# A change to a kernel

A Trainium2 kernel in raw Bass. Each change is traced through the code before it is run; then its result is given, and at the end why.

## The inputs

From the reference program:

~~~python
kernel_name = 'mk_metaformer_d2_conv_nchw96_r2_6967a9'
~~~

The reference program's inputs, by name, type and shape:

~~~text
x: float32 [4, 48, 64, 64]
L0_conv_in_w: float32 [96, 48]
L0_conv_in_b: float32 [96]
L0_conv_dw_w: float32 [96, 1, 3, 3]
L0_conv_dw_b: float32 [96]
L0_conv_x_proj_weight: float32 [4, 5, 96]
L0_conv_dt_projs_weight: float32 [4, 96, 3]
L0_conv_dt_projs_bias: float32 [4, 96]
L0_conv_A_logs: float32 [384, 1]
L0_conv_Ds: float32 [384]
L0_conv_ln_w: float32 [96]
L0_conv_ln_b: float32 [96]
L0_conv_out_w: float32 [48, 96]
L0_conv_out_b: float32 [48]
L0_ffn_W1: float32 [192, 48]
L0_ffn_b1: float32 [192]
L0_ffn_W2: float32 [48, 192]
L0_ffn_b2: float32 [48]
L1_conv_in_proj_w: float32 [192, 48]
L1_conv_conv2d_w: float32 [96, 1, 3, 3]
L1_conv_m_in_proj_w: float32 [192, 96]
L1_conv_m_conv1d_w: float32 [96, 1, 3]
L1_conv_m_conv1d_b: float32 [96]
L1_conv_m_x_proj_w: float32 [38, 96]
L1_conv_m_dt_proj_w: float32 [96, 6]
L1_conv_m_dt_proj_b: float32 [96]
L1_conv_m_A_log: float32 [96, 16]
L1_conv_m_D: float32 [96]
L1_conv_m_out_proj_w: float32 [96, 96]
L1_conv_out_proj_w: float32 [48, 96]
L1_ffn_W1: float32 [192, 48]
L1_ffn_b1: float32 [192]
L1_ffn_W2: float32 [48, 192]
L1_ffn_b2: float32 [48]
~~~

## The kernel

This version passes the check below. Parts that the changes do not touch are left out, as marked.

~~~python
from contextlib import ExitStack
import concourse.bass as bass
from concourse import mybir
F32 = mybir.dt.float32
BF16 = mybir.dt.bfloat16
F16 = mybir.dt.float16
F8 = mybir.dt.float8e5
ALU = mybir.AluOpType
ACT = mybir.ActivationFunctionType
B, C, H, W = 4, 48, 64, 64
T = H * W
DI = 96
K4 = 4
# ... lines 14 to 16 left out
P = 128
J = DI // 32
ROWS = 8
CH = ROWS * W
NCH = T // CH
TC = 1024
NTC = T // TC
EPS5, EPS6 = 0, 1
CIN = 113
LOG_EXP_SET, LOG_SET, SILU_SET = "natural_log_exp_and_others", "natural_log", "silu_and_others"
UNITS = NCH * B
SLOTS = 4
CS = 256
NCS = T // CS
LEAD = 4
def done(i):
    return i + 1 + LEAD
def freed(i, slots=2):
    return i + 1 - slots + LEAD
# ... lines 36 to 39 left out
def lead(eng, *sems):
    for sem in sems:
        eng.sem_inc(sem, LEAD)
# ... lines 43 to 47 left out
    def sb(self, name, shape, dtype=F32):
        return self.scope.enter_context(self.nc.sbuf_tensor(name, shape, dtype))
    def ps(self, name, shape, dtype=F32):
        return self.scope.enter_context(self.nc.psum_tensor(name, shape, dtype))
    def sem(self, name):
        handle = self.nc.alloc_semaphore(name=name)
        self.sems.append(handle)
        return handle
class Weights:
    def __init__(self, nc, m, D, G, ps, ps_dt, ps_low):
        self.nc, self.D, self.G, self.ps_dt, self.ps_low = nc, D, G, ps_dt, ps_low
# ... lines 59 to 64 left out
        self.ones = m.sb("ones", [DI, P])
# ... lines 66 to 70 left out
        self.dtw = m.sb("dtw", [B * R0 + 1, J * K4 * P])
        self.dt_parts = [m.sb(f"dt_part{i}", [B * R0 + 1, J * K4 * P], BF16) for i in range(3)]
        self.zero, self.one = m.sb("zero", [C + 1, B * W]), m.sb("one", [B, T])
        self.ps = ps
        (self.consts, self.loaded, self.filled, self.bias_mm, self.cast, self.made, self.split, self.alog_exp, self.stored,
         self.shaped, self.early_loaded, self.conv_made) = (
            m.sem(f"w_{n}") for n in ("consts", "loaded", "filled", "bias_mm", "cast", "made", "split", "alog_exp", "stored",
# ... lines 78 to 84 stand in the diff
        self.loads += [(self.raw[:], D["pack_raw"]), (self.raw33[:], D["pack_33"])]
        dtb = views("pack_33", D["pack_33"])["l1_dtw"][32:33, :, 0:32]
        self.loads += [(G["gate64"][64:64 + C, :], D["pack_c"])]
        self.loads += [(G["wdt"][DI:DI + 1, 0:DI].rearrange("o (j d) -> o j d", j=J), dtb)]
# ... lines 89 to 94 stand in the diff
            act.dma_start(self.xp6[:, j, :], self.D["l1_xdt"][0:32, j, 0:R1].rearrange("d r -> r d"),
                          allow_slow_non_contiguous=True).then_inc(self.loaded, 16)
    def act_alog(self, act):
        act.wait_ge(self.loaded, 16 * (len(self.loads) + J))
        for n in range(4):
            rows = slice(32 * n, 32 * n + 32)
            self.nc.scalar.activation(self.G["a1"][rows], self.R["l1_alog"][rows, :, n::4], ACT.Exp).then_inc(self.alog_exp, 1)
        self.nc.scalar.activation(self.G["ln1"][:], self.G["eps"][:, 2:3], ACT.Ln).then_inc(self.alog_exp, 1)
    def sp_first(self, sp):
        for dst, src in self.first:
            sp.dma_start(dst, src).then_inc(self.consts, 16)
    def sp_border(self, sp):
        sp.wait_ge(self.filled, 2)
        xpad = self.D["xpad"]
# ... lines 109 to 111 left out
        sp.dma_start(xpad[:, C, 1:H + 1, :].rearrange("b r w -> b (r w)"), self.one[:]).then_inc(self.stored, 16)
    def sp_store(self, sp):
        sp.wait_ge(self.split, 5)
        for i in range(3):
            sp.dma_start(self.D["dtw0"][i], self.dt_parts[i][:]).then_inc(self.stored, 16)
        sp.wait_ge(self.stored, 16 * 6)
        sp.nop(nofuse=True)
# ... lines 119 to 130 left out
    def pool_shape(self, pool):
        nc, G, R, n = self.nc, self.G, self.R, 0
        pool.wait_ge(self.split, 5)
        pool.wait_ge(self.early_loaded, 16 * len(self.early))
        nc.gpsimd.memset(self.ones[:], 1.0).then_inc(self.shaped, 1)
# ... lines 136 to 143 left out
        for j in range(J):
            rows = slice(32 * j, 32 * j + 32)
# ... lines 146 to 150 left out
                nc.gpsimd.tensor_copy(G["wdt"][rows, DI + at:DI + at + NS].rearrange("p (g i) -> p g i", g=2),
                                      xbc[:, first:first + 2, :]).then_inc(self.shaped, 1)
            nc.gpsimd.tensor_copy(G["seld"][rows, :], R["ident"][rows, rows]).then_inc(self.shaped, 1)
        pool.wait_ge(self.shaped, 18)
        rows = slice(DI, P)
# ... lines 156 to 158 left out
    def pe_bias(self, pe):
        pe.wait_ge(self.loaded, 16 * (len(self.loads) + J))
        for j in range(J):
            last = self.nc.tensor.matmul(self.ps, self.out0[:, j, 0, :], self.lnb[:, j:j + 1],
                                         start=(j == 0), stop=(j == J - 1))
        last.then_inc(self.bias_mm, 1)
        self.nc.tensor.matmul(self.ps_dt, self.xp6[:].rearrange("r j d -> r (j d)"), self.dt1[0:R1, :, 0:32], start=True,
                              stop=True).then_inc(self.bias_mm, 1)
        pe.wait_ge(self.shaped, 4)
        for k in range(3):
            self.nc.tensor.matmul(self.ps_low[0:CIN, k, 0:DI], self.ones[:, 0:CIN], self.diag[:, k, :], start=True,
                                  stop=True).then_inc(self.bias_mm, 1)
# ... lines 171 to 175 left out
    def dve_make(self, dve):
        nc, G, made, cast = self.nc, self.G, self.made, self.cast
        dve.wait_ge(self.loaded, 16 * (len(self.loads) + J))
        for j in range(J):
            nc.vector.tensor_scalar(G["out0"][:, j], self.out0[:, j], self.lnw[:, j:j + 1], None, ALU.mult).then_inc(made, 1)
        dve.wait_ge(self.bias_mm, 5)
        nc.vector.tensor_copy(G["wdt"][0:DI, 0:DI], self.ps_dt).then_inc(made, 1)
        for rows, k in ((slice(0, 64), 1), (slice(64, CIN), 2)):
            nc.vector.tensor_tensor(G["low1"][rows], self.in_w[1][rows], self.ps_low[rows, k, 0:DI], ALU.mult).then_inc(made, 1)
        nc.vector.tensor_tensor(G["left1"][:], self.in_w[1][0:C + 1], self.ps_low[0:C + 1, 0, 0:DI], ALU.mult).then_inc(made, 1)
        nc.vector.tensor_tensor(G["out0_bias"][:], self.ps, self.outb[:], ALU.add).then_inc(made, 1)
        for i in range(2):
            nc.vector.tensor_copy(G[f"w1_{i}"][:], self.wf[i][0][:], saturate=False).then_inc(made, 1)
            nc.vector.tensor_copy(G[f"w2_{i}"][:], self.wf[i][1][:], saturate=False).then_inc(made, 1)
            nc.vector.tensor_copy(self.b8[i][0][:], self.wf[i][2][:], saturate=False).then_inc(cast, 1)
            nc.vector.tensor_copy(self.b8[i][1][:], self.wf[i][3][:], saturate=False).then_inc(cast, 1)
        dve.wait_ge(cast, 4)
        for i in range(2):
            nc.vector.tensor_copy(G[f"b1_{i}"][:], self.b8[i][0][:]).then_inc(made, 1)
            nc.vector.tensor_copy(G[f"b2_{i}"][:], self.b8[i][1][:]).then_inc(made, 1)
        dve.wait_ge(self.alog_exp, 5)
        nc.vector.tensor_scalar(G["ln1"][:], G["ln1"][:], -1.0, None, ALU.mult).then_inc(made, 1)
        nc.vector.tensor_scalar(G["a1"][:], G["a1"][:], -1.0, None, ALU.mult).then_inc(made, 1)
class Norm:
    def __init__(self, nc, m, G, tag, eps, q, sq, rs):
        self.nc, self.G, self.eps, self.q, self.sq, self.rs = nc, G, eps, q, sq, rs
        self.centred, self.squared, self.var, self.log, self.rstd = (
            m.sem(f"{tag}_{x}") for x in ("centred", "squared", "var", "log", "rstd"))
    def pe_centre(self, src, s):
        for p in range(2):
            last = self.nc.tensor.matmul(self.q[s][:, p, :], self.G["cmat"][:], src[:, p, :], start=True, stop=True)
# ... lines 207 to 210 left out
    def pe_var(self, pe, i, s):
        pe.wait_ge(self.squared, i + 1)
        for p in range(2):
            last = self.nc.tensor.matmul(self.q[s][:, 2 + p, :], self.G["omat"][:], self.sq[s][:, p, :],
# ... lines 215 to 230 left out
class Ffn:
    def __init__(self, nc, m, G, layer, q, sq, rs):
        self.nc, self.G, self.layer, self.q = nc, G, layer, q
# ... lines 234 to 239 left out
        self.x_ready, self.biased, self.hid8, self.out_mm, self.out16, self.outb, self.done = (
            m.sem(f"f{layer}_{x}") for x in ("x_ready", "biased", "hid8", "out_mm", "out16", "outb", "done"))
    def dve_quantise(self, dve, i, s):
        self.norm.dve_scale(dve, i, s, self.x8[s][:]).then_inc(self.x_ready, 1)
    def pe_hidden(self, pe, i, s, p):
# ... lines 245 to 249 left out
        pe.nop(nofuse=True)
        for u in range(4):
            last = self.nc.tensor.matmul(self.q[s][0:DI, u, :], w1[:, u, :], self.x8[s][:, p, :],
# ... lines 253 to 274 left out
        dve.nop(nofuse=True)
        self.nc.vector.tensor_copy(self.h8[s][:], self.h16[s][:], saturate=False).then_inc(self.hid8, 1)
    def pe_out(self, pe, i, s):
        w2 = self.G[f"w2_{self.layer}"]
        pe.wait_ge(self.hid8, i + 1)
        pe.nop(nofuse=True)
        for p in range(2):
            for hf in range(2):
                for bl in range(2):
                    rows, u = slice(64 * bl, 64 * bl + 64), 2 * bl + hf
                    last = self.nc.tensor.matmul(self.q[s][rows, p, :], w2[:, u, rows], self.h8[s][:, 4 * p + u, :],
# ... lines 286 to 298 left out
def load_x(sp, tile, src, i, sem, size=CH):
    for bl in range(2):
        sp.dma_start(tile[64 * bl:64 * bl + C, :, :], src[bl::2, :, tokens(i, size)].rearrange("p c t -> c p t")).then_inc(sem, 16)
def store_x(sp, dst, tile, i, sem, size=CH):
    for bl in range(2):
        sp.dma_start(dst[bl::2, :, tokens(i, size)].rearrange("p c t -> c p t"), tile[64 * bl:64 * bl + C, :, :]).then_inc(sem, 16)
def store_xn(sp, xpad, tile, i, sem, size=CH):
    rows = size // W
# ... lines 307 to 309 left out
def load_dense(sp, tile, src, i, sem, size=CH):
    sp.dma_start(tile, src[:, :, tokens(i, size)].rearrange("b d t -> d b t")).then_inc(sem, 16)
def store_dense(sp, dst, tile, i, sem, size=CH):
    sp.dma_start(dst[:, :, tokens(i, size)].rearrange("b d t -> d b t"), tile[:]).then_inc(sem, 16)
def load_pack(sp, tile, src, i, sem, size=CH):
    sp.dma_start(tile[:], src[:, :, tokens(i, size)].rearrange("j p t -> p j t")).then_inc(sem, 16)
def store_pack(sp, dst, tile, i, sem, size=CH):
    sp.dma_start(dst[:, :, tokens(i, size)].rearrange("j p t -> p j t"), tile[:]).then_inc(sem, 16)
def load_unpacked(sp, tile, src, i, sem, size=CH):
# ... lines 319 to 321 left out
def store_unpacked(sp, dst, tile, i, sem, size=CH):
# ... lines 323 to 325 left out
def in_flight(eng, *stages, slots=SLOTS, chunks=NCS):
    def steps(i0, first, exists):
# ... lines 328 to 335 left out
def stages_of(chain, slots=SLOTS, **stages):
    turn = sum(chain.values()) / slots
    start, place = 0, {"load": (slots, 0.5 * turn)}
    for name, length in chain.items():
        place[name] = (slots - 1 - int(start // turn), start % turn)
# ... lines 341 to 350 left out
def over_pairs(eng, n, back, step):
    def run(i0, parts, first=False, last=False):
        for mth in parts:
            def at(d):
                c, part = divmod(mth + d, n)
# ... lines 356 to 361 left out
def take(*stages):
    def step(at):
        for d, stage in stages:
            if at(-d) is not None:
                stage(*at(-d))
    return step
class Conv:
    def __init__(self, nc, m, tag, pairs, inner, taps, cv, q, q1):
        self.nc, self.pairs, self.inner, self.taps, self.cv, self.q, self.q1 = nc, pairs, inner, taps, cv, q, q1
        self.low, self.acc = ([m.sb(f"{tag}_{n}{r}", [DI, CH]) for r in range(2)] for n in ("low", "acc"))
        self.inner_mm, self.low_out, self.pair_mm, self.tap, self.tapped = (
            m.sem(f"{tag}_{n}") for n in ("inner_mm", "low_out", "pair_mm", "tap", "tapped"))
    def lead_pe(self, pe):
# ... lines 375 to 385 stand in the diff
        for tap in (1, 0, 2):
            o, i = COLUMNS[tap]
            last = self.nc.tensor.matmul(out[:, :, o], self.pairs[:, tap, :], src[:, :, i], start=(tap == 1), stop=(tap == 2))
        last.then_inc(self.pair_mm, 1)
    def copy_low(self, act, b, u):
        act.wait_ge(self.inner_mm, done(u))
        act.wait_ge(self.tapped, freed(u))
        self.nc.scalar.activation(self.low[b % 2][:], self.q1[b % 2][:], ACT.Identity).then_inc(self.low_out, 1)
    def add_taps(self, dve, b, u):
        r = b % 2
        dve.wait_ge(self.low_out, done(u))
        dve.wait_ge(self.pair_mm, done(u))
        acc, low, q = (t[:].rearrange("d (r w) -> d r w", w=W) for t in (self.acc[r], self.low[r], self.q[r]))
        for k, tap in enumerate((1, 0, 2)):
            o, i = COLUMNS[tap]
            if k:
                dve.wait_ge(self.tap, 2 * u + k + LEAD)
            before = acc if k else q
            self.nc.vector.scalar_tensor_tensor(acc[:, :, o], low[:, :, i], self.taps[:, tap:tap + 1], before[:, :, o],
                                                ALU.mult, ALU.add).then_inc(self.tap if k < 2 else self.tapped, 1)
COLUMNS = ((slice(1, W), slice(0, W - 1)), (slice(0, W), slice(0, W)), (slice(0, W - 1), slice(1, W)))
# ... lines 407 to 415 stand in the diff
        x, xn, sq, rs = ([m.sb(f"n_{n}{s}", [P, 2, CS]) for s in range(SLOTS)] for n in ("x", "xn", "sq", "rs"))
        cv = [m.sb(f"a_cv{s}", [P, B, (ROWS + 2) * W]) for s in range(2)]
        z = [m.sb(f"a_z{s}", [DI, B, CH]) for s in range(2)]
        bc = [m.sb(f"a_bc{s}", [DI, 3, CH], BF16) for s in range(2)]
        rest = [m.sb(f"a_rest{s}", [DI, CH]) for s in range(2)]
        qn = [m.ps(f"n_q{s}", [P, 4, CS]) for s in range(SLOTS)]
        def bank(s, half):
            return qn[s][0:DI, 2 * half:2 * half + 2, :].rearrange("d a t -> d (a t)")
        q = [bank(3, r) for r in range(2)]
        norm = Norm(nc, m, G, "n", EPS6, qn, sq, rs)
        zeroed, ready, act_z, proj, hi, left, mid, lo = (
# ... lines 427 to 435 stand in the diff
            return n % SLOTS if n < AHEAD else 0
        def norm_at(u):
            i, b = u // B, u % B
            n = 2 * i + AHEAD + b // 2
            return n if b % 2 == 0 and 0 <= u < UNITS and n < NCS else None
        @block.gpsimd
        def _(pool):
            for s in range(SLOTS):
                nc.gpsimd.memset(x[s][:], 0.0).then_inc(zeroed, 1)
            weights.pool_fill(pool)
            for s in range(2):
                nc.gpsimd.memset(cv[s][:], 0.0).then_inc(zeroed, 1)
# ... lines 448 to 450 left out
        def _(sp):
            weights.sp_first(sp)
            sp.wait_ge(zeroed, SLOTS)
            def load(n):
                if n >= NCS:
                    return
                s = n % SLOTS
                if n >= SLOTS:
                    sp.wait_ge(norm.centred, done(n - SLOTS))
                load_x(sp, x[s], D["x"], n, x_loaded[s], CS)
            def store(n):
                if n >= NCS:
                    return
                sp.wait_ge(ready, n + 1)
                store_xn(sp, D["xpad"], xn[n % SLOTS], n, xn_stored[n % SLOTS], CS)
                load(n + SLOTS)
            def load_rows(i):
                s = i % 2
                if i == 0:
                    sp.wait_ge(zeroed, SLOTS + 2)
                    sp.wait_ge(weights.stored, 16 * 3)
                if i >= 2:
                    sp.wait_ge(conv.pair_mm, done(B * (i - 2) + B - 1))
# ... lines 474 to 502 left out
            for s in range(2):
                sp.wait_ge(stored[s], (NCH // 2) * nst)
        @block.tensor
        def _(pe):
            conv.lead_pe(pe)
            lead(pe, proj, norm.centred)
            pe.wait_ge(weights.consts, 16 * len(weights.first))
            def centre(n):
                pe.wait_ge(x_loaded[n % SLOTS], 32 * (n // SLOTS + 1))
                if n >= SLOTS:
                    pe.wait_ge(ready, n if n > SLOTS else 1)
# ... lines 514 to 516 left out
            def convolve(u):
                i, b = u // B, u % B
                if u == 0:
                    pe.wait_ge(ready, SLOTS)
                    pe.wait_ge(weights.conv_made, 2)
# ... lines 522 to 524 left out
            def project(u):
                i, b = u // B, u % B
                s = i % 2
                if b == 0:
                    pe.wait_ge(left, freed(i))
                pe.wait_ge(act_z, done(u))
                last = nc.tensor.matmul(q[s], G["l0_xproj"][:, b, :], z[s][:, b, :], start=(b == 0), stop=(b == B - 1))
                if b == B - 1:
                    last.then_inc(proj, 1)
# ... lines 534 to 538 left out
            for u in range(UNITS + 2):
                if u < UNITS:
                    convolve(u)
                if u >= 2:
                    project(u - 2)
                if norm_at(u) is not None:
# ... lines 545 to 553 stand in the diff
            lead(act, conv.low_out, act_z, hi, mid)
            weights.act_load(act)
            act.wait_ge(weights.consts, 16 * len(weights.first))
            def silu(u):
# ... lines 558 to 561 left out
                act.wait_ge(conv.tapped, done(u))
                nc.scalar.activation(z[s][:, b, :], conv.acc[b % 2][:], ACT.Silu, bias=G["l0_dwb"][:, 0:1]).then_inc(act_z, 1)
            def split_hi(i):
# ... lines 565 to 567 left out
                nc.scalar.activation(bc[i % 2][:, 0, :], q[i % 2], ACT.Identity).then_inc(hi, 1)
            def split_mid(i):
                act.wait_ge(left, done(i))
                nc.scalar.activation(bc[i % 2][:, 1, :], rest[i % 2][:], ACT.Identity).then_inc(mid, 1)
            for n in range(AHEAD + 1):
                if n < AHEAD:
# ... lines 574 to 579 stand in the diff
                if u < UNITS:
                    conv.copy_low(act, u % B, u)
                if 1 <= u <= UNITS:
# ... lines 583 to 586 left out
                    split_mid((u - 4) // B)
                if norm_at(u) is not None:
                    norm.act_square(act, norm_at(u), 0)
# ... lines 590 to 598 stand in the diff
            lead(dve, left, lo)
            def scale(n):
                if n >= SLOTS:
                    dve.wait_ge(xn_stored[n % SLOTS], 32 * (n // SLOTS))
                norm.dve_scale(dve, n, slot(n), xn[n % SLOTS][:]).then_inc(ready, 1)
            def taps(u):
                dve.wait_ge(act_z, freed(u))
                conv.add_taps(dve, u % B, u)
            def split_left(i):
                s = i % 2
                dve.wait_ge(hi, done(i))
                nc.vector.tensor_tensor(rest[s][:], q[s], bc[s][:, 0, :], ALU.subtract).then_inc(left, 1)
# ... lines 611 to 614 left out
            for n in range(AHEAD):
                scale(n)
            weights.dve_conv(dve)
            for u in range(UNITS + 4):
                if norm_at(u - 2) is not None:
                    scale(norm_at(u - 2))
                if u < UNITS:
                    taps(u)
                if u >= 3 and (u - 3) % B == B - 1:
# ... lines 624 to 643 stand in the diff
        q_a = [m.ps(f"b_qa{s}", [P, TC]) for s in range(2)]
        (bc_loaded, w_loaded, a_loaded, z_loaded, y_begun, a_exp, a_ready, d_ready, dt_mm, b_mm, c_mm, absd, expd,
         lnd, delta, da_ready, u_ready, driven, scanned, read, added, merged, y_stored) = (
            m.sem(f"b_{n}") for n in (
                "bc_loaded", "w_loaded", "a_loaded", "z_loaded", "y_begun", "a_exp", "a_ready", "d_ready",
                "dt_mm", "b_mm", "c_mm", "absd", "expd", "lnd", "delta", "da_ready", "u_ready", "driven", "scanned",
                "read", "added", "merged", "y_stored"))
        order = [(1, 1, 0), (3, 1, 1), (0, 0, 0), (2, 0, 1)]
        steps = [(k, col, back, NTC - 1 - c if back else c, c == 0) for k, col, back in order for c in range(NTC)]
        n = len(steps)
        dt_loaded = [m.sem(f"b_dt_loaded{k}") for k in range(K4)]
        nw = 16 * (len(W_PARTS) + 1)
        block = scope.enter_context(nc.Block())
        def seen(tile, col, piece, parts=1, part=0):
            size = T // NTC // parts
            start = piece * (T // NTC) + part * size
# ... lines 660 to 665 stand in the diff
            return 2 * i + v + 1 + LEAD
        def in_order(back):
            return ((0, 1), (1, 0)) if back else ((0, 0), (1, 1))
        def adds_done(j, st):
            return (n - NTC) * j + max(0, st + 1 - NTC) + LEAD
# ... lines 671 to 718 stand in the diff
        def _(pe):
            lead(pe, dt_mm, b_mm, c_mm)
            def dt_of(j, st):
# ... lines 722 to 741 stand in the diff
                        if st < n:
                            spread(j, st, o, q_b, 0, driven, b_mm)
                        if st > 0:
                            spread(j, st - 1, o, q_c, K4, read, c_mm)
                    if st + 2 < n:
                        dt_of(j, st + 2)
                    elif more and st < n:
                        dt_of(j + 1, st + 2 - n)
# ... lines 750 to 756 stand in the diff
        def _(act):
# ... lines 758 to 781 stand in the diff
                        act.wait_ge(delta, freed(i))
                        nc.scalar.activation(sp_l[s][:], q_dt[:], ACT.Abs).then_inc(absd, 1)
                        act.wait_ge(absd, done(i))
                        nc.scalar.activation(sp_l[s][:], sp_l[s][:], ACT.Exp, scale=-1.0).then_inc(expd, 1)
                        act.wait_ge(expd, done(i))
# ... lines 787 to 797 stand in the diff
            def delta_of(i, s):
                dve.wait_ge(lnd, done(i))
                dve.wait_ge(da_ready, freed(i))
                dve.wait_ge(u_ready, freed(i))
                nc.vector.scalar_tensor_tensor(dl[s][:], q_dt[:], 0.0, sp_l[s][:], ALU.max, ALU.add).then_inc(delta, 1)
            def drive(i, s, o, v):
                part = slice(v * CH, v * CH + CH)
                dve.wait_ge(u_ready, done(i))
                dve.wait_ge(b_mm, half(i, o))
                nc.vector.tensor_tensor(u[s][:, part], u[s][:, part], q_b[:], ALU.mult).then_inc(driven, 1)
            def scan(i, s, back, first):
                way = slice(None, None, -1) if back else slice(None)
                dve.wait_ge(driven, half(i, 1))
                dve.wait_ge(da_ready, done(i))
# ... lines 812 to 814 left out
                nc.vector.tensor_tensor_scan(h[s][:, way], q_a[s][:, way], u[s][:, way], carried,
                                             ALU.mult, ALU.add).then_inc(scanned, 1)
            def times_c(j, st, o):
                i, s, piece = j * n + st, st % 2, steps[st][3]
                v = in_order(steps[st][2])[o][1]
                part = slice(v * CH, v * CH + CH)
                dve.wait_ge(scanned, done(i))
                dve.wait_ge(c_mm, half(i, o))
                if st < NTC:
                    dve.wait_ge(merged, NTC * j + LEAD)
                    at = piece * TC + v * CH
                    nc.vector.tensor_tensor(ycol[:, at:at + CH], h[s][:, part], q_c[:], ALU.mult).then_inc(read, 1)
                else:
# ... lines 828 to 837 stand in the diff
                        drive(i, s, o, v)
                        if st > 0:
                            times_c(j, st - 1, o)
                        if o == 0 and (st + 1 < n or more):
                            delta_of(i + 1, 1 - s)
# ... lines 843 to 864 stand in the diff
                        i, s = j * n + st, st % 2
                        k, col, back, piece, first = steps[st]
# ... lines 867 to 880 stand in the diff
def back0_phase(nc, D, G, sems):
    with ExitStack() as scope:
        m = Mem(nc, scope, sems)
# ... lines 884 to 898 left out
        def _(pool):
# ... lines 900 to 902 left out
            def add_three(src, s, i, half, whole):
                nc.gpsimd.tensor_tensor(ys[s][:], src[s][:, 0, :], src[s][:, 1, :], ALU.add).then_inc(half, 1)
                pool.wait_ge(half, done(i))
                nc.gpsimd.tensor_tensor(ys[s][:], ys[s][:], src[s][:, 2, :], ALU.add).then_inc(whole, 1)
            def y_sum(pool, i, s):
                pool.wait_ge(loaded[s], dma_done(i, s, 48, SLOTS))
                pool.wait_ge(var, freed(i, SLOTS))
# ... lines 910 to 915 left out
        def _(sp):
# ... lines 917 to 920 left out
            def load(sp, i, s):
                sp.wait_ge(x1, freed(i, SLOTS))
                sp.nop(nofuse=True)
                load_x(sp, xin[s], D["x"], i, loaded[s], CS)
                load_pack(sp, y[s], D["y0"], i, loaded[s], CS)
            def store(sp, i, s):
                sp.wait_ge(ffn.done, done(i))
                sp.nop(nofuse=True)
                store_x(sp, D["x2"], x[s], i, stored[s], CS)
# ... lines 930 to 940 left out
        def _(pe):
# ... lines 942 to 949 left out
            def project(pe, i, s):
                pe.wait_ge(normed, done(i))
                for j in range(J):
                    for p in range(2):
                        rows = slice(64 * p, 64 * p + 64)
                        last = nc.tensor.matmul(q[s][:, 1 + 2 * p, :], G["out0"][rows, j, p, :], y[s][rows, j, :],
# ... lines 956 to 1007 left out
def mid1_phase(nc, D, G, sems):
    with ExitStack() as scope:
# ... lines 1010 to 1026 left out
        q_a = m.ps("m_qa", [P, J, CH])
# ... lines 1028 to 1037 left out
        cv_loaded, gt_stored, dldu_stored, dlb_loaded, bt_loaded, y_stored = (
# ... lines 1039 to 1049 left out
        def steps(k):
# ... lines 1051 to 1198 left out
                    nc.tensor.matmul(out[:, :, o], G["conv1"][:, tap, :], src[:, :, i], start=(tap == 1), stop=False)
# ... lines 1200 to 1236 left out
                nc.tensor.matmul(q_g[:], G["wdt"][:], xm[v % 4][:], start=True, stop=True).then_inc(dt_mm, 1)
# ... lines 1238 to 1277 left out
        def _(act):
# ... lines 1279 to 1318 left out
            def taps(v):
# ... lines 1320 to 1326 left out
                for k in range(3):
                    nc.scalar.activation(tp[k][:], u1[v % HIST][:, k:k + CH], ACT.Identity,
                                         scale=G["l1_c1w"][:, k:k + 1]).then_inc(taps_out, 1)
# ... lines 1330 to 1359 left out
            def decay(k):
# ... lines 1361 to 1365 left out
                for j in range(J):
                    if k >= 1:
                        act.wait_ge(scanned, 3 * (k - 1) + j + 1)
                    nc.scalar.activation(q_a[:, j, :], dlb[u % 2][:, j, :], ACT.Exp,
                                         scale=G["a1"][:, j, n:n + 1]).then_inc(da, 1)
# ... lines 1371 to 1433 left out
def back1_phase(nc, D, G, sems):
    with ExitStack() as scope:
# ... lines 1436 to 1439 left out
        zeroed, inner, gated, proj, x3 = (m.sem(f"g_{n}") for n in ("zeroed", "inner", "gated", "proj", "x3"))
# ... lines 1441 to 1449 left out
        def _(sp):
# ... lines 1451 to 1453 left out
            def load(sp, i, s):
                sp.wait_ge(x3, freed(i, SLOTS))
                sp.nop(nofuse=True)
                load_x(sp, xin[s], D["x2"], i, loaded[s], CS)
                load_dense(sp, y[s][:], D["y1"], i, loaded[s], CS)
                load_dense(sp, gt[s][:], D["gate1"], i, loaded[s], CS)
            def store(sp, i, s):
                sp.wait_ge(ffn.done, done(i))
                sp.nop(nofuse=True)
                store_x(sp, D["out"], x[s], i, stored[s], CS)
# ... lines 1464 to 1468 left out
        def _(pe):
            lead(pe, inner, proj, ffn.norm.centred)
            def inner_proj(pe, i, s):
                pe.wait_ge(loaded[s], dma_done(i, s, 64, SLOTS))
                pe.wait_ge(ffn.done, freed(i, SLOTS))
                for b in range(B):
                    last = nc.tensor.matmul(q[s][0:DI, b, :], G["l1_mout"][:], y[s][:, b, :], start=True, stop=True)
                last.then_inc(inner, 1)
            def project(pe, i, s):
                pe.wait_ge(gated, done(i))
                for p in range(2):
                    for bl in range(2):
                        rows = slice(64 * bl, 64 * bl + 64)
                        last = nc.tensor.matmul(q[s][rows, p, :], G["l1_out"][:, bl, rows], y[s][:, 2 * p + bl, :],
# ... lines 1483 to 1526 left out
def place(pack, name):
    at = 0
    for other, columns in PACKS[pack][2]:
        if other == name:
            return slice(at, at + width(columns))
        at += width(columns)
def views(pack, tile):
    found = {}
    for name, columns in PACKS[pack][2]:
        if place(pack, name).stop > tile.shape[1]:
            continue
        view = tile[:, place(pack, name)]
        if len(columns) == 2:
            view = view.rearrange("p (a b) -> p a b", a=columns[0])
        elif len(columns) == 3:
# ... lines 1542 to 1548 stand in the diff
KEPT += [(f"{n}_{i}", s, t) for i in range(2) for n, s, t in
         (("w1", [P, 4, DI], F8), ("w2", [DI, 4, P], F8), ("b1", [DI, 2], F32), ("b2", [P, 1], F32))]
SCRATCH = [("xpad", [B, C + 1, H + 2, W], F32), ("z0", [J, P, T], F32), ("dt0", [3, B * K4 * R0, T], BF16),
           ("bc0", [3, 32, T], BF16), ("dtw0", [3, B * R0 + 1, J * K4 * P], BF16), ("y0", [J, P, T], F32), ("x2", [B, C, T], F32),
            ("gate1", [B, DI, T], F32), ("brow", [UNITS, NS, CH], F32), ("dldu", [UNITS, 2, DI, CH], F32),
            ("y1", [B, DI, T], F32)]
def build(nc, D):
    for name, shape, dtype in SCRATCH:
        D[name] = nc.dram_tensor(f"scratch_{name}", shape, dtype, kind="Internal").ap()
    with ExitStack() as whole:
        G = {name: whole.enter_context(nc.sbuf_tensor(f"k_{name}", shape, dtype)) for name, shape, dtype in KEPT}
        for pack, (rows, dtype, arrays) in PACKS.items():
# ... lines 1561 to 1563 left out
            G[pack] = whole.enter_context(nc.sbuf_tensor(f"k_{pack}", [rows, columns], dtype))
# ... lines 1565 to 1575 left out
def kernel(**inputs):
# ... lines 1577 to 1595 left out
    selbc0 = np.zeros((3, 2 * K4, B, 2 * K4, B, 32), f32)
# ... lines 1597 to 1605 left out
    def conv(name, in_w, in_b, dw):
        put[f"{name}_in"] = np.zeros((CIN, DI), f32)
        put[f"{name}_dw"] = np.zeros((CIN, 3, DI), f32)
        for top, row in ((0, 0), (64, 1)):
# ... lines 1610 to 1693 left out
    for pack, (rows, _, arrays) in PACKS.items():
        put[pack] = np.concatenate([np.asarray(put.pop(name)).reshape(rows, width(columns)) for name, columns in arrays], axis=1)
    nc = bacc.Bacc("TRN2", target_bir_lowering=False, num_devices=1)
    D, arrays = {}, {}
    for name, v in put.items():
        v = np.ascontiguousarray(v)
        arrays[f"in_{name}"] = v
        D[name] = nc.dram_tensor(f"in_{name}", list(v.shape), mybir.dt.from_np(v.dtype), kind="ExternalInput").ap()
    D["out"] = nc.dram_tensor("out_x", [B, C, T], F32, kind="ExternalOutput").ap()
# ... lines 1703 to 1705 left out
~~~

## The check

Each version is built for the chip and then run in the instruction-level simulator with its race detector on. The run must end, and the outputs must be finite and agree with the reference within bounds. A version can fail by a data race, a semaphore race, a deadlock, NaN or inf, wrong values, a read of memory that it has not written, or a refusal by the build. The simulator fills memory that was never written with NaN and refuses most reads of bytes that still belong to an earlier tile.

## Change 1, to the kernel above

~~~diff
--- before.py
+++ after.py
@@ -78,7 +78,6 @@
                                       "shaped", "early_loaded", "conv_made"))
         self.first = [(G["pack_norm"][:], D["pack_norm"])]
         self.early = [(G[name][:], D[name]) for name in ("pack_cin", "pack_d")]
-        self.early += [(G["inner0"][:], D["pack_cin"][0:C + 1, place("pack_cin", "c0_in")])]
         self.loads = [(self.dtw[:], D["l0_dt"])]
         self.loads += [(G[name][:], D[name][:, 0:G[name].shape[1]]) for name in PACKS
                        if name in G and name not in ("pack_norm", "pack_cin", "pack_d")]
@@ -89,6 +88,7 @@
     def act_load(self, act):
         for dst, src in self.early:
             act.dma_start(dst, src).then_inc(self.early_loaded, 16)
+    def act_load_rest(self, act):
         for dst, src in self.loads:
             act.dma_start(dst, src).then_inc(self.loaded, 16)
         for j in range(J):
@@ -375,11 +375,16 @@
         lead(pe, self.inner_mm, self.pair_mm)
     def lead_dve(self, dve):
         lead(dve, self.tap, self.tapped)
+    def inner_of(self, pe, s, b, u):
+        rows, at = (slice(0, C + 1), 2 * W) if b % 2 == 0 else (slice(64, CIN), W)
+        pe.wait_ge(self.low_out, freed(u))
+        self.nc.tensor.matmul(self.q1[b % 2][:], self.inner[rows, :], self.cv[s][rows, b, at:at + CH],
+                              start=True, stop=True).then_inc(self.inner_mm, 1)
     def products(self, pe, s, b, u):
         r = b % 2
-        pe.wait_ge(self.low_out, freed(u))
-        self.nc.tensor.matmul(self.q1[r][:], self.inner[:], self.cv[s][0:C + 1, b, 2 * W:2 * W + CH],
-                              start=True, stop=True).then_inc(self.inner_mm, 1)
+        if r == 0:
+            self.inner_of(pe, s, b, u)
+            self.inner_of(pe, s, b + 1, u + 1)
         pe.wait_ge(self.tapped, freed(u))
         out = self.q[r][:].rearrange("d (r w) -> d r w", w=W)
         src = self.cv[s][0:CIN, b, 0:CH].rearrange("c (r w) -> c r w", w=W)
@@ -407,9 +412,10 @@
 def load_conv(sp, cv, xpad, i, sem):
     sp.dma_start(cv[0:C + 1, :, :],
                  xpad[:, :, bass.ds(i * ROWS, ROWS + 2), :].rearrange("b c r w -> c b (r w)")).then_inc(sem, 16)
-    sp.dma_start(cv[64:64 + C + 1, :, 0:CH],
-                 xpad[:, :, bass.ds(i * ROWS + 1, ROWS), :].rearrange("b c r w -> c b (r w)")).then_inc(sem, 16)
+    sp.dma_start(cv[64:64 + C + 1, :, 0:CH + W],
+                 xpad[:, :, bass.ds(i * ROWS + 1, ROWS + 1), :].rearrange("b c r w -> c b (r w)")).then_inc(sem, 16)
 AHEAD = 5
+PREPARE = 25
 def front0_phase(nc, D, G, sems):
     with ExitStack() as scope:
         m = Mem(nc, scope, sems)
@@ -427,9 +433,9 @@
             m.sem(f"a_{n}") for n in ("zeroed", "ready", "act_z", "proj", "hi", "left", "mid", "lo"))
         x_loaded, xn_stored = ([m.sem(f"n_{n}{s}") for s in range(SLOTS)] for n in ("x_loaded", "xn_stored"))
         loaded, stored = ([m.sem(f"a_{n}{s}") for s in range(2)] for n in ("loaded", "stored"))
-        conv = Conv(nc, m, "a", G["conv0"], G["inner0"], G["c0_low"], cv, [bank(1, r) for r in range(2)],
+        conv = Conv(nc, m, "a", G["conv0"], G["c0_in"], G["c0_low"], cv, [bank(1, r) for r in range(2)],
                     [bank(2, r) for r in range(2)])
-        weights = Weights(nc, m, D, G, qn[0][:, 0, 0:1], qn[1][0:DI, 0, 0:DI], qn[2])
+        weights = Weights(nc, m, D, G, qn[0][:, 0, 0:1], qn[0][0:DI, 0, P:P + DI], qn[0][:, 1:4, :])
         nst = 16 * (J + 2)
         block = scope.enter_context(nc.Block())
         def slot(n):
@@ -545,9 +551,9 @@
                     centre(norm_at(u))
                 if norm_at(u - 1) is not None:
                     var(norm_at(u - 1))
-            pe.wait_ge(left, done(NCH - 1))
-            pe.wait_ge(ready, NCS)
-            weights.pe_bias(pe)
+                if u == PREPARE:
+                    pe.wait_ge(ready, NCS)
+                    weights.pe_bias(pe)
         @block.scalar
         def _(act):
             act.preload_act_table_set(LOG_EXP_SET)
@@ -574,6 +580,7 @@
                     norm.act_square(act, n, slot(n))
                 if n > 0:
                     norm.act_rstd(act, n - 1, slot(n - 1))
+            weights.act_load_rest(act)
             act.preload_act_table_set(SILU_SET)
             act.wait_ge(weights.early_loaded, 16 * len(weights.early))
             for u in range(UNITS + 4):
@@ -590,9 +597,9 @@
                 if norm_at(u - 1) is not None:
                     act.preload_act_table_set(LOG_EXP_SET)
                     norm.act_rstd(act, norm_at(u - 1), 0)
+                    if norm_at(u - 1) == NCS - 1:
+                        weights.act_alog(act)
                     act.preload_act_table_set(SILU_SET)
-            act.preload_act_table_set(LOG_EXP_SET)
-            weights.act_alog(act)
         @block.vector
         def _(dve):
             conv.lead_dve(dve)
@@ -624,20 +631,21 @@
                     split_left((u - 3) // B)
                 if u >= 4 and (u - 4) % B == B - 1:
                     split_lo((u - 4) // B)
-            weights.dve_make(dve)
+                if u == PREPARE + 1:
+                    weights.dve_make(dve)
 X_PARTS, W_PARTS = (0, 0, 0, 1, 1, 2), (0, 1, 2, 0, 1, 0)
 DTR = B * R0
 BIAS_ROW = DTR * len(X_PARTS)
 def scan0_phase(nc, D, G, sems):
     with ExitStack() as scope:
         m = Mem(nc, scope, sems)
-        z, yrow, ycol = (m.sb(f"b_{n}", [P, T]) for n in ("z", "yrow", "ycol"))
+        z = [m.sb(f"b_z{r}", [P, T]) for r in range(2)]
+        yrow, ycol = (m.sb(f"b_{n}", [P, T]) for n in ("yrow", "ycol"))
         dtx = [m.sb(f"b_dt{k}", [BIAS_ROW + 3, T], BF16) for k in range(K4)]
         bcx = m.sb("b_bc", [DI, T], BF16)
-        wdt = m.sb("b_wdt", [BIAS_ROW + 3, K4, P], BF16)
-        a0 = m.sb("b_a", [P, K4])
-        ds = m.sb("b_ds", [P, K4])
-        dsum = m.sb("b_dsum", [P, 1])
+        wdt = m.sb("b_wdt", [BIAS_ROW + 3, J, K4, P], BF16)
+        a0, ds = (m.sb(f"b_{n}", [P, J, K4]) for n in ("a", "ds"))
+        dsum = m.sb("b_dsum", [P, J])
         sp_l, dl, u, h, g = ([m.sb(f"b_{n}{s}", [P, TC]) for s in range(2)] for n in ("l", "dl", "u", "h", "g"))
         q_dt = m.ps("b_qdt", [P, TC])
         q_b, q_c = m.ps("b_qb", [P, CH]), m.ps("b_qc", [P, CH])
@@ -660,6 +668,13 @@
             if not col:
                 return tile[:, start:start + size]
             return tile.rearrange("p (h w) -> p w h", h=H)[:, start // H:(start + size) // H, :]
+        def seen_rows(tile, col, piece, v):
+            if not col:
+                return seen(tile, col, piece, TC // CH, v)
+            start = (piece * TC + v * CH) // H
+            return tile.rearrange("p (h w) -> p h w", h=H)[:, :, start:start + CH // H]
+        def by_rows(ap, col):
+            return ap.rearrange("p (w h) -> p h w", h=H) if col else ap
         def by_column(ap, col):
             return ap.rearrange("p (w h) -> p w h", h=H) if col else ap
         def half(i, v):
@@ -671,48 +686,30 @@
         @block.sync
         def _(sp):
             def load_dt(k):
-                row = 0
-                for part in range(3):
-                    count = X_PARTS.count(part)
-                    src = D["dt0"][part, DTR * k:DTR * k + DTR, :].unsqueeze(0).broadcast_to([count, DTR, T])
-                    sp.dma_start(dtx[k][row:row + count * DTR, :], src).then_inc(dt_loaded[k], 16)
-                    row += count * DTR
-                sp.dma_start(dtx[k][row:row + 3, :], D["ones"].broadcast_to([3, T])).then_inc(dt_loaded[k], 16)
-            def load_w(j):
-                for g, part in enumerate(W_PARTS):
-                    sp.dma_start(wdt[DTR * g:DTR * g + DTR].rearrange("r k p -> r (k p)"),
-                                 D["dtw0"][part, 0:DTR, bass.ds(j * (K4 * P), K4 * P)]).then_inc(w_loaded, 16)
-                sp.dma_start(wdt[BIAS_ROW:BIAS_ROW + 3].rearrange("r k p -> r (k p)"),
-                             D["dtw0"][:, DTR, bass.ds(j * (K4 * P), K4 * P)]).then_inc(w_loaded, 16)
-            def load_a(j):
-                sp.dma_start(a0[:], D["l0_alog"][bass.ds(j, 1)].rearrange("o p k -> (o p) k")).then_inc(a_loaded, 16)
-                sp.dma_start(ds[:], D["l0_Ds"][bass.ds(j, 1)].rearrange("o p k -> (o p) k")).then_inc(a_loaded, 16)
+                for g, part in enumerate(X_PARTS):
+                    sp.dma_start(dtx[k][DTR * g:DTR * g + DTR, :], D["dt0"][part, DTR * k:DTR * k + DTR, :]).then_inc(dt_loaded[k], 16)
+                sp.dma_start(dtx[k][BIAS_ROW:BIAS_ROW + 3, :], D["ones"].broadcast_to([3, T])).then_inc(dt_loaded[k], 16)
             def load_z(j):
-                sp.dma_start(z[:], D["z0"][bass.ds(j, 1)].rearrange("o p t -> (o p) t")).then_inc(z_loaded, 16)
-            def reload(j):
-                for used, per_step, load in ((dt_mm, 1, load_w), (da_ready, 1, load_a), (u_ready, 1, load_z)):
-                    sp.wait_ge(used, per_step * (j * n) + LEAD)
-                    sp.nop(nofuse=True)
-                    load(j)
+                sp.dma_start(z[j % 2][:], D["z0"][j]).then_inc(z_loaded, 16)
             def store(j):
                 for c in range(NTC):
                     piece = steps[3 * NTC + c][3]
                     sp.wait_ge(added, adds_done(j, 3 * NTC + c))
                     sp.nop(nofuse=True)
-                    part = bass.ds(piece * TC, TC)
-                    sp.dma_start(D["y0"][bass.ds(j, 1), :, part].rearrange("o p t -> (o p) t"), yrow[:, part]).then_inc(y_stored, 16)
+                    part = slice(piece * TC, piece * TC + TC)
+                    sp.dma_start(D["y0"][j, :, part], yrow[:, part]).then_inc(y_stored, 16)
             sp.sem_inc(y_stored, 16 * NTC)
             load_dt(order[0][0])
-            sp.wait_ge(w_loaded, nw)
-            sp.wait_ge(dt_loaded[order[0][0]], 64)
             load_z(0)
             sp.dma_start(bcx[:], D["bc0"].rearrange("a r t -> (a r) t")).then_inc(bc_loaded, 16)
             for k, _, _ in order[1:]:
                 load_dt(k)
-            with sp.Fori(0, J - 1) as j:
-                reload(j + 1)
+            load_z(1)
+            for j in range(J):
+                if j + 2 < J:
+                    sp.wait_ge(u_ready, j * n + n + LEAD)
+                    load_z(j + 2)
                 store(j)
-            store(J - 1)
             sp.wait_ge(y_stored, 16 * NTC * (J + 1))
             sp.nop(nofuse=True)
         @block.tensor
@@ -722,20 +719,20 @@
                 i, s = j * n + st, st % 2
                 k, col, back, piece, first = steps[st]
                 if st == 0:
-                    pe.wait_ge(w_loaded, nw * j + nw)
+                    pe.wait_ge(w_loaded, nw)
                 if first:
-                    pe.wait_ge(dt_loaded[k], 64)
+                    pe.wait_ge(dt_loaded[k], 16 * (len(X_PARTS) + 1))
                 pe.wait_ge(delta, freed(i, 1))
                 for v in range(TC // CH):
-                    last = nc.tensor.matmul(by_column(q_dt[:, v * CH:v * CH + CH], col), wdt[:, k, :],
-                                            seen(dtx[k][:], col, piece, TC // CH, v), start=True, stop=True)
+                    last = nc.tensor.matmul(by_rows(q_dt[:, v * CH:v * CH + CH], col), wdt[:, j, k, :],
+                                            seen_rows(dtx[k][:], col, piece, v), start=True, stop=True)
                 last.then_inc(dt_mm, 1)
             def spread(j, st, o, q, row, used, ready):
                 k, col, back, piece, first = steps[st]
                 v = in_order(back)[o][1]
                 pe.wait_ge(used, half(j * n + st, o) - 1)
-                nc.tensor.matmul(by_column(q[:], col), G["selbc0"][:, row + k, :],
-                                 seen(bcx[:], col, piece, TC // CH, v), start=True, stop=True).then_inc(ready, 1)
+                nc.tensor.matmul(by_rows(q[:], col), G["selbc0"][:, row + k, :],
+                                 seen_rows(bcx[:], col, piece, v), start=True, stop=True).then_inc(ready, 1)
             def turn(j, more):
                 for st in range(n + 1):
                     for o in range(2):
@@ -750,7 +747,7 @@
             dt_of(0, 0)
             dt_of(0, 1)
             pe.wait_ge(bc_loaded, 16)
-            with pe.Fori(0, J - 1) as j:
+            for j in range(J - 1):
                 turn(j, True)
             turn(J - 1, False)
         @block.scalar
@@ -758,24 +755,23 @@
             act.preload_act_table_set(LOG_EXP_SET)
             lead(act, absd, expd, lnd, da_ready)
             for g, part in enumerate(W_PARTS):
-                act.dma_start(wdt[DTR * g:DTR * g + DTR].rearrange("r k p -> r (k p)"),
-                              D["dtw0"][part, 0:DTR, 0:K4 * P]).then_inc(w_loaded, 16)
-            act.dma_start(wdt[BIAS_ROW:BIAS_ROW + 3].rearrange("r k p -> r (k p)"),
-                          D["dtw0"][:, DTR, 0:K4 * P]).then_inc(w_loaded, 16)
-            act.dma_start(a0[:], D["l0_alog"][0]).then_inc(a_loaded, 16)
-            act.dma_start(ds[:], D["l0_Ds"][0]).then_inc(a_loaded, 16)
-            with act.Fori(0, J) as j:
+                act.dma_start(wdt[DTR * g:DTR * g + DTR].rearrange("r j k p -> r (j k p)"),
+                              D["dtw0"][part, 0:DTR, :]).then_inc(w_loaded, 16)
+            act.dma_start(wdt[BIAS_ROW:BIAS_ROW + 3].rearrange("r j k p -> r (j k p)"),
+                          D["dtw0"][:, DTR, :]).then_inc(w_loaded, 16)
+            act.dma_start(a0[:], D["l0_alog"].rearrange("j p k -> p j k")).then_inc(a_loaded, 16)
+            act.dma_start(ds[:], D["l0_Ds"].rearrange("j p k -> p j k")).then_inc(a_loaded, 16)
+            act.wait_ge(a_loaded, 32)
+            nc.scalar.activation(a0[:], a0[:], ACT.Exp).then_inc(a_exp, 1)
+            act.wait_ge(a_ready, 1)
+            for j in range(J):
                 for st in range(n + 1):
                     if st > 0:
-                        if st == 1:
-                            act.wait_ge(a_loaded, 32 * j + 32)
-                            nc.scalar.activation(a0[:], a0[:], ACT.Exp).then_inc(a_exp, 1)
-                            act.wait_ge(a_ready, j + 1)
                         i, s = j * n + st - 1, (st - 1) % 2
                         act.wait_ge(delta, done(i))
                         k = steps[st - 1][0]
                         act.wait_ge(scanned, freed(i))
-                        nc.scalar.activation(q_a[s][:], dl[s][:], ACT.Exp, scale=a0[:, k:k + 1]).then_inc(da_ready, 1)
+                        nc.scalar.activation(q_a[s][:], dl[s][:], ACT.Exp, scale=a0[:, j, k:k + 1]).then_inc(da_ready, 1)
                     if st < n:
                         i, s = j * n + st, st % 2
                         act.wait_ge(dt_mm, done(i))
@@ -787,11 +783,11 @@
                         nc.scalar.activation(sp_l[s][:], sp_l[s][:], ACT.Ln, bias=G["eps"][:, 2:3]).then_inc(lnd, 1)
                     if NTC <= st < 2 * NTC:
                         if st == NTC:
-                            act.wait_ge(d_ready, j + 1)
+                            act.wait_ge(d_ready, 1)
                             act.wait_ge(y_stored, 16 * NTC * j + 16 * NTC)
                             act.wait_ge(z_loaded, 16 * j + 16)
                         piece = slice((st - NTC) * TC, (st - NTC + 1) * TC)
-                        nc.scalar.activation(yrow[:, piece], z[:, piece], ACT.Identity, scale=dsum[:, 0:1]).then_inc(y_begun, 1)
+                        nc.scalar.activation(yrow[:, piece], z[j % 2][:, piece], ACT.Identity, scale=dsum[:, j:j + 1]).then_inc(y_begun, 1)
         @block.vector
         def _(dve):
             lead(dve, delta, driven, scanned, read)
@@ -828,10 +824,6 @@
                     dve.wait_ge(added, adds_done(j, st - 2))
                     nc.vector.tensor_tensor(g[s][:, part], h[s][:, part], q_c[:], ALU.mult).then_inc(read, 1)
             def turn(j, more):
-                dve.wait_ge(a_loaded, 32 * j + 32)
-                nc.vector.reduce_sum(dsum[:], ds[:], mybir.AxisListType.X).then_inc(d_ready, 1)
-                dve.wait_ge(a_exp, j + 1)
-                nc.vector.tensor_scalar(a0[:], a0[:], -1.0, None, ALU.mult).then_inc(a_ready, 1)
                 for st in range(n):
                     i, s = j * n + st, st % 2
                     for o, v in in_order(steps[st][2]):
@@ -843,22 +835,26 @@
                     scan(i, s, steps[st][2], steps[st][4])
                 for o in range(2):
                     times_c(j, n - 1, o)
+            dve.wait_ge(a_loaded, 32)
+            nc.vector.reduce_sum(dsum[:], ds[:], mybir.AxisListType.X).then_inc(d_ready, 1)
+            dve.wait_ge(a_exp, 1)
+            nc.vector.tensor_scalar(a0[:], a0[:], -1.0, None, ALU.mult).then_inc(a_ready, 1)
             delta_of(0, 0)
-            with dve.Fori(0, J - 1) as j:
+            for j in range(J - 1):
                 turn(j, True)
             turn(J - 1, False)
         @block.gpsimd
         def _(pool):
             lead(pool, u_ready, added, merged)
-            def merge(j, c):
+            def merge(j, m, c):
                 rows = slice(c * TC // W, (c + 1) * TC // W)
                 part = yrow[:, c * TC:c * TC + TC].rearrange("p (h w) -> p h w", w=W)
-                if c == 0:
+                if m == 0:
                     pool.wait_ge(y_begun, NTC * j + NTC)
                     pool.wait_ge(added, adds_done(j, 2 * NTC - 1))
                 nc.gpsimd.tensor_tensor(part, part, ycol[:].rearrange("p (w h) -> p h w", w=W)[:, rows, :],
                                         ALU.add).then_inc(merged, 1)
-            with pool.Fori(0, J) as j:
+            for j in range(J):
                 pool.wait_ge(z_loaded, 16 * j + 16)
                 for st in range(n + 2):
                     if st < n:
@@ -867,14 +863,16 @@
                         pool.wait_ge(delta, done(i))
                         pool.wait_ge(scanned, freed(i))
                         nc.gpsimd.tensor_tensor(by_column(u[s][:], col), by_column(dl[s][:], col),
-                                                seen(z[:], col, piece), ALU.mult).then_inc(u_ready, 1)
+                                                seen(z[j % 2][:], col, piece), ALU.mult).then_inc(u_ready, 1)
                     if st - 2 >= NTC:
                         i, s = j * n + st - 2, (st - 2) % 2
                         k, col, back, piece, first = steps[st - 2]
                         pool.wait_ge(read, half(i, 1))
-                        if not col and st - 2 < 3 * NTC:
-                            merge(j, piece)
-                            pool.wait_ge(merged, NTC * j + piece + 1 + LEAD)
+                        if not col:
+                            m, odd = divmod(st - 2 - 2 * NTC, 2)
+                            if odd == 0:
+                                merge(j, m, steps[3 * NTC + m][3])
+                            pool.wait_ge(merged, NTC * j + m + 1 + LEAD)
                         y = (yrow, ycol)[col][:, piece * TC:piece * TC + TC]
                         pool.wait_ge(added, adds_done(j, st - 3))
                         nc.gpsimd.tensor_tensor(y, y, g[s][:], ALU.add).then_inc(added, 1)
@@ -1542,7 +1540,7 @@
             view = view.rearrange("p (a b c) -> p a b c", a=columns[0], b=columns[1])
         found[name] = view
     return found
-KEPT = [("conv0", [CIN, 3, DI], F32), ("conv1", [CIN, 3, DI], F32), ("inner0", [C + 1, DI], F32),
+KEPT = [("conv0", [CIN, 3, DI], F32), ("conv1", [CIN, 3, DI], F32),
         ("low1", [CIN, DI], F32), ("left1", [C + 1, DI], F32), ("wdt", [DI + 1, P], F32), ("gate64", [64 + C, DI], F32), ("dmat", [DI, DI], F32),
         ("seld", [P, 32], F32), ("selc", [P, NS, 32], F32), ("minus1", [P, 1], F32),
         ("ln1", [P, 1], F32), ("out0", [P, J, 2, P], F32), ("out0_bias", [P, 1], F32), ("a1", [P, J, 4], F32)]
~~~

### Trace

1. Hunks in order.
- `inner0` load dropped from `early`; `act_load` split, with `act_load_rest` carrying `loads` and `xp6` (`loaded`).
- `inner_of` added: two inner matmuls issued at even units, rows 0:49 or 64:113 of `cv`, into `q1[0]`, `q1[1]`.
- `load_conv` second copy widened to CH+W columns; `PREPARE = 25`.
- `Conv` takes `c0_in`; two of the three `Weights` PSUM views move into `qn[0]`, where the first already was.
- `pe_bias`, `act_alog` and `dve_make` move inside the unit loops.
- scan0: two `z` tiles; `wdt`, `a0`, `ds`, `dsum` hold all J; `seen_rows` and `by_rows` added; SP, PE, ACT, DVE and Pool loops unrolled; `z_loaded` now serves two early loads; w/a loads happen once.
- Merge order changed (`merged`, `yrow`, `ycol`).
- `inner0` removed from `KEPT`.

2. Does the odd unit read the right bytes? Lower copy: `cv[0:49]` starts at xpad row 8i and is read from 2W, so row 8i+2. Upper copy: `cv[64:113]` starts at 8i+1 and is read from W, also 8i+2. The read ends at 576 = CH+W, which the new load covers. At i=7 the rows are 57..65, and H+2 = 66. In bounds. `low1` multiplies `in_w[1]` on both halves, consistent with a weight block repeated at row 64; the fill of `c0_in` itself is left out. Both operands start at partition 64, so they match.

3. Can `inner_of(u+1)` overwrite an unread `q1[1]`? At u=0 the waits are `low_out` >= 3 and >= 4, both given by the lead of 4. At u=2 the second wait is freed(3)=6=done(1), which is `copy_low(1)`. ACT reaches `copy_low(1)` in its iteration 1, needing nothing from PE unit 2. `copy_low(u)` waits done(u) on increments that one engine makes in order. The two row tiles write different banks, `bank(2,0)` and `bank(2,1)`: each `qn` is 4 KiB, two banks. No fault here.

4. Is `qn[0]` free at u=25? After AHEAD every norm uses slot 0. The last is n=15, from 2i+5+b//2 = 15 at i=5, b=0, u=20. PE does its var at 21, ACT its rstd at 21, DVE its scale at 22. `pe.wait_ge(ready, NCS)` follows all these reads. Convolution uses `qn[1]`, `qn[2]`; projection uses `qn[3]`. Bias column 0, dt columns 128:224 and low k=0 at 256:352 share one bank, but the groups are finished one after another on PE and start at row 0, so a later start clears bits and not data. The columns are disjoint.

5. Can the moved work deadlock? DVE reaches `dve_make` at u=26 and waits `bias_mm` 5 and `alog_exp` 5. PE supplies the first after convolve(25) and project(23); project(23) needs silu(23), hence taps(23), already behind DVE. ACT supplies the second at u=21 once `loaded` is complete, and those DMAs are issued before the unit loop. `shaped` comes from Pool after `split`. The calling place of `sp_store` is left out, so its order against the late loads cannot be judged. No printed cycle.

6. scan0 column views. At piece 1, v=1, `start` = (1024+512)//64 = 24; source is [p, 64, 24:32], output is `q` viewed [p, 64, 8]. The old pair named the same elements transposed. Sizes agree, 512 columns, one bank.

7. dt and weight loads. Seven DMAs increment `dt_loaded[k]`, and PE waits 16*7. Seven increment `w_loaded`, against `nw` = 16*7. `a_loaded` is waited at its full 32. `a0` goes Exp, `a_exp` 1, negate, `a_ready` 1, and `reduce_sum` gives [P, J]. Each wait asks for the full total of its semaphore, so which DMA ends first is immaterial. The `z` growth is 16 KiB; the scan tiles sum to about 147 KiB, leaving ample room.

8. Merge order. With n=16, NTC=4: m=0..3 fall at steps 8, 10, 12, 14 and merge pieces 3, 2, 1, 0. Adds run on pieces 0,1,2,3 and then 3,2,1,0. Store c takes piece 3-c after add 12+c, by which time m=c has merged. The merged wait 4j+m+1+LEAD counts exactly these. Correct.

9. Is `z[0]` free for `load_z(2)`? SP waits `u_ready` >= 16+4. ACT reads `z[0]` at st 4..7, and Pool waits `y_begun` 4 at its merge m=0, before issuing u of st 15. That orders the overwrite.

10. Does `z_loaded` still tell which tile landed? SP issues `load_z(0)`, then bcx and dt loads, then `load_z(1)`, with no wait between them. Both do `.then_inc(z_loaded, 16)`. Pool in turn 0 does `pool.wait_ge(z_loaded, 16 * j + 16)` = 16, and ACT waits the same. Formerly the second load came only after `sp.wait_ge(used, ...)` on `u_ready`, so 16 could mean only load 0. That wait has gone.

11. Could the shared SP queue order them? The Trainium skill (DMA page) says completion is not FIFO per issuing engine: each of the 16 engines adds its own +1, and with two DMAs in flight on one semaphore the earlier threshold can pass on the later one's increments. It asks for one semaphore per in-flight slot. Nothing makes `load_z(1)` wait for `z_loaded` 16 or for a consumer of it. So the value 16 may be met by increments of `z[1]` while part of `z[0]` is stale. Pool's first `u` multiply reads `z[0]` behind that wait alone. The suspicion stands.

12. Weighing. The convolution, PSUM move and merge hold on the printed lines. The fault found is the wait for 16 on `z_loaded`, which increments of two unordered DMAs can meet. It is structural and holds on every schedule as a semaphore race, while stale data would need unlucky timing. The forecast is that the race detector reports a semaphore race on `z_loaded` in scan0.

Verdict before the run: it fails with a semaphore race (chance of passing: 14 in 100).

### Result

The version failed with a semaphore race.

~~~text
SemaphoreRace: Pool (I-3758) waits for semaphore $145 b_z_loaded >= 16, which can be met by SP (I-1504) (incremented it to 16) and also by SP (I-1527) (incremented it to 32): on hardware the wait may pass after either.
~~~

## Trying a fix

Steps 10 and 11 found this fault: I-1504 is likely `load_z(0)` and I-1527 `load_z(1)`, both on `b_z_loaded`, whose 16 Pool's I-3758 awaits. Load 2 is likewise unordered against load 1, so a semaphore per `z` tile cures the wait for 32 too.

~~~diff
--- before.py
+++ after.py
@@ -651,8 +651,8 @@
         q_b, q_c = m.ps("b_qb", [P, CH]), m.ps("b_qc", [P, CH])
         q_a = [m.ps(f"b_qa{s}", [P, TC]) for s in range(2)]
-        (bc_loaded, w_loaded, a_loaded, z_loaded, y_begun, a_exp, a_ready, d_ready, dt_mm, b_mm, c_mm, absd, expd,
+        (bc_loaded, w_loaded, a_loaded, y_begun, a_exp, a_ready, d_ready, dt_mm, b_mm, c_mm, absd, expd,
          lnd, delta, da_ready, u_ready, driven, scanned, read, added, merged, y_stored) = (
             m.sem(f"b_{n}") for n in (
-                "bc_loaded", "w_loaded", "a_loaded", "z_loaded", "y_begun", "a_exp", "a_ready", "d_ready",
+                "bc_loaded", "w_loaded", "a_loaded", "y_begun", "a_exp", "a_ready", "d_ready",
                 "dt_mm", "b_mm", "c_mm", "absd", "expd", "lnd", "delta", "da_ready", "u_ready", "driven", "scanned",
                 "read", "added", "merged", "y_stored"))
@@ -661,4 +661,5 @@
         n = len(steps)
         dt_loaded = [m.sem(f"b_dt_loaded{k}") for k in range(K4)]
+        z_loaded = [m.sem(f"b_z_loaded{r}") for r in range(2)]
         nw = 16 * (len(W_PARTS) + 1)
         block = scope.enter_context(nc.Block())
@@ -691,5 +692,5 @@
                 sp.dma_start(dtx[k][BIAS_ROW:BIAS_ROW + 3, :], D["ones"].broadcast_to([3, T])).then_inc(dt_loaded[k], 16)
             def load_z(j):
-                sp.dma_start(z[j % 2][:], D["z0"][j]).then_inc(z_loaded, 16)
+                sp.dma_start(z[j % 2][:], D["z0"][j]).then_inc(z_loaded[j % 2], 16)
             def store(j):
                 for c in range(NTC):
@@ -786,5 +787,5 @@
                             act.wait_ge(d_ready, 1)
                             act.wait_ge(y_stored, 16 * NTC * j + 16 * NTC)
-                            act.wait_ge(z_loaded, 16 * j + 16)
+                            act.wait_ge(z_loaded[j % 2], 16 * (j // 2) + 16)
                         piece = slice((st - NTC) * TC, (st - NTC + 1) * TC)
                         nc.scalar.activation(yrow[:, piece], z[j % 2][:, piece], ACT.Identity, scale=dsum[:, j:j + 1]).then_inc(y_begun, 1)
@@ -856,5 +857,5 @@
                                         ALU.add).then_inc(merged, 1)
             for j in range(J):
-                pool.wait_ge(z_loaded, 16 * j + 16)
+                pool.wait_ge(z_loaded[j % 2], 16 * (j // 2) + 16)
                 for st in range(n + 2):
                     if st < n:
~~~

Load 1 alone increments the second semaphore. Loads 0 and 2 share the first, but load 2 follows `u_ready` 20, hence Pool's wait for 16 and, through `y_begun` 4, that of ACT. The thresholds become 16, 16 and 32. One more semaphore is allocated, no wait is added and no cycle arises. What remains is a fault that this message hid, in a left-out line or later in the phase, so passing is likely. Chance of passing: 83 in 100.

The patched version passed the check.

The run confirms that one semaphore per `z` tile passes the check; the patched version was not run on a chip. The patch cures the fault: each threshold is now met only by loads into its own tile, and load 2 stands behind `u_ready` 20. It gives up nothing of the change, keeps the early load of the second tile and costs one more semaphore. Its ACT and Pool hunks were not tested apart.

## Why change 1 failed

The Trainium skill's DMA page gives the rule that decides the case: one semaphore per in-flight slot, because each of up to 16 engines adds its own +1. In the kernel before the change, `reload` waited `u_ready` for n + LEAD = 20 before the second load, which follows Pool's first wait. An increment ordered after the wait, or after the increments that the wait counted, is safe. Change 1 issues `load_z(1)` with no wait, so its increments are ordered after neither.

A fast engine can give two counts while a slow one gives none. The page reports stale partitions from this on trn2, so a chip can be harmed too, with Pool multiplying stale `z[0]`. That was not run here.

The trace in hindsight. The forecast before the first run was right, and steps 10 and 11 decided it. Step 2 left the fill of `c0_in` open and step 5 the place of `sp_store`; both lie in left-out lines. The pass of the patched version, which changes only `z_loaded`, settles both for this check. The room in step 7 also rested on kept tiles that it did not sum, and the build accepted it.

To carry over. When a reload is turned into a prefetch into a second buffer, check whether the old wait that kept its DMA behind the consumer is gone. If both DMAs can be in flight, a shared semaphore's lower threshold no longer tells which buffer landed.
